# A change to a kernel

A Trainium2 kernel in raw Bass. Each change is traced through the code before it is run; then its result is given, and at the end why.

## The inputs

From the reference program:

~~~python
kernel_name = 'mk_perceiver_d1_seqx_r8_4116b9'
~~~

The reference program's inputs, by name, type and shape:

~~~text
x: float32 [4, 128, 128]
ctx_1024: float32 [4, 2048, 128]
mask_BxS2_bf1: bool [4, 2048]
L0_xattn_ln1_s: float32 [128]
L0_xattn_ln1_b: float32 [128]
L0_xattn_lnc_s: float32 [128]
L0_xattn_lnc_b: float32 [128]
L0_xattn_Wq: float32 [128, 1024]
L0_xattn_Wkv: float32 [128, 2048]
L0_xattn_null_kv: float32 [2, 64]
L0_xattn_Wo: float32 [1024, 128]
L0_xattn_lno_s: float32 [128]
L0_xattn_lno_b: float32 [128]
L0_attn_Wq: float32 [128, 128]
L0_attn_bq: float32 [128]
L0_attn_Wk: float32 [128, 128]
L0_attn_bk: float32 [128]
L0_attn_Wv: float32 [128, 128]
L0_attn_bv: float32 [128]
L0_attn_Wo: float32 [128, 128]
L0_attn_norm_w: float32 [8]
L0_ffn_ln_g: float32 [128]
L0_ffn_ln_b: float32 [128]
L0_ffn_attn_w: float32 [128, 128]
L0_ffn_attn_b: float32 [128]
L0_ffn_gate_w: float32 [128, 8]
L0_ffn_w1: float32 [8, 128, 512]
L0_ffn_b1: float32 [8, 512]
L0_ffn_w2: float32 [8, 512, 128]
L0_ffn_b2: float32 [8, 128]
L0_ffn_next_w: float32 [128, 128]
L0_ffn_next_b: float32 [128]
~~~

## The kernel

This version passes the check below. Parts that the changes do not touch are left out, as marked.

~~~python
from contextlib import ExitStack
import numpy as np
import concourse.bass as bass
from concourse import mybir
ALU = mybir.AluOpType
ACT = mybir.ActivationFunctionType
AX_X = mybir.AxisListType.X
F32 = mybir.dt.float32
F16 = mybir.dt.float16
U8 = mybir.dt.uint8
P = 128
B = 4
NCTX = 2048
JT = NCTX // P
NT = B * JT
# ... lines 16 to 26 left out
WSCALE = 64.0
# ... lines 28 to 32 left out
R_BQKV, R_NEXTB, R_LNOS, R_LNOB, R_NW = 0, 3 * P, 4 * P, 5 * P, 6 * P
NROW = R_NW + D2
M_AW, M_NEXT, M_ATTN = 0, 4, 5
def build(nc, x, ctx_in, mask, Wq, Wkv, Wo, w1, w2, vectors, spread, squares, rope, out):
    with ExitStack() as ctx:
# ... lines 38 to 40 left out
        def S(name):
            if name not in sems:
                sems[name] = ctx.enter_context(nc.semaphore(name))
            return sems[name]
        cx = sb("cx", [P, NT, P])
        cs = sb("cs", [P, 3, 4, JT, P], F16)
        qh = sb("qh", [P, NHEADS * P], F16)
        ql = sb("ql", [P, NHEADS * P], F16)
        pw = sb("pw", [P, 4, UK])
        ph = sb("ph", [P, 2, NCTX], F16)
        pl = sb("pl", [P, 2, NCTX], F16)
        ring = sb("ring", [P, 6144])
        pT = ring[:, :].bitcast(F16).rearrange("p (s w t q) -> p s w t q", s=3, w=2, t=JT)
# ... lines 54 to 74 left out
        w_parts = [cxf[:, 2048 * k:2048 * (k + 1)].bitcast(F16) for k in range(4)]
# ... lines 76 to 81 left out
        mless = sb("mless", [P, NT])
# ... lines 83 to 85 left out
        causal = sb("causal", [P, P])
        ident16 = sb("ident16", [P, P], F16)
        awT = sb("awT", [P, 4 * P])
        rowb = sb("rowb", [P, NROW])
        bqkv, nextb = rowb[:, R_BQKV:R_NEXTB], rowb[:, R_NEXTB:R_LNOS]
        lnos, lnob, nw = rowb[:, R_LNOS:R_LNOB], rowb[:, R_LNOB:R_NW], rowb[:, R_NW:NROW]
        late_w = sb("late_w", [P, 2, P])
        nextw, attnw = late_w[:, 0, :], late_w[:, 1, :]
# ... lines 94 to 118 left out
        mv_b = sb("mv_b", [P, B, JT, 2])
# ... lines 120 to 127 left out
        ps = ctx.enter_context(nc.psum_tensor("ps", [P, 8, 512], F32))
# ... lines 129 to 142 left out
        st = st_flat.bitcast(F16).rearrange("p (b s h c) -> p b s h c", b=B, s=2, h=H2)
        patt = [stage[:, k] for k in range(4)] + [pw[:, k, :] for k in range(2)]
        PATT = (0, 1, 2, 5, 4, 3, 0, 1)
        hb = pw[:, 0:2].rearrange("p a n -> p (a n)")
        hg = pw[:, 2:4].rearrange("p a n -> p (a n)")
        zT = phf[:, 0:512]
        w3, wh, x2 = (four(phf[:, 512 * k:512 * (k + 1)]) for k in range(1, 4))
        wnT, xaT, yT = plf[:, 0:512], plf[:, 512:1024], plf[:, 1536:2048]
        xah, xal = plf[:, 1024:1280].bitcast(F16), plf[:, 1280:1536].bitcast(F16)
        hgh, hgl = ring[:, 2048:3072].bitcast(F16), ring[:, 3072:4096].bitcast(F16)
        fg, fin = (four(ring[:, 512 * k:512 * (k + 1)]) for k in range(2))
        nm2 = sb("nm2", [P, B])
        b1_row = sb("b1_row", [8, 4, P])
        b1_pick = xnT[0:8, 0:256].bitcast(F16)
        b1_hi = xnT[0:8, 256:512].bitcast(F16).rearrange("p (c n) -> p c n", c=4)
        b1_lo = [m[0:8, :].bitcast(F16).rearrange("p (c n) -> p c n", c=2) for m in (dmat, lmat)]
        def stT(b):
            flat = (qhf, qlf)[b // 2][:, 2048 + 512 * (b % 2):2560 + 512 * (b % 2)]
            return flat.bitcast(F16).rearrange("p (s g n) -> p s g n", s=2, g=4)
        ST_BANK = (0, 1, 4, 2)
        S2 = (1, 2, 0, 1, 0, 1, 0, 1)
        Z_BANK = 5
# ... lines 165 to 171 stand in the diff
        def scores2_of(hb_):
            return psf[:, 1024 * S2[hb_]:1024 * S2[hb_] + 1024]
        def by_parity(banks):
            return banks.rearrange("p (o j n) -> p o j n", o=2, n=P)
        def of_head(flat, h):
            return flat.rearrange("p (b h n) -> p h b n", b=B, h=H)[:, h]
        def o_bank(h):
            return 6 + h % 2
        def spare_bank(i):
            return 6 + (i + 1) % 2
        def region(unit):
            return REGION[unit % 2 if unit < 8 else (unit + 1) % 3]
        TURNS = (12, 13, 14, 15, 25, 27, 29, 31, 41, 43, 45, 47)
        NORMS = {1: {7: (0, 4), 8: (4, 8), 9: (8, 12), 10: (12, 16)},
                 2: {20: (0, 3), 21: (3, 6), 22: (6, 8), 24: (8, 11), 25: (11, 14), 26: (14, 16)},
                 3: {36: (0, 3), 37: (3, 6), 38: (6, 8), 40: (8, 11), 41: (11, 14), 42: (14, 16)}}
        ROOTS = {1: (5, 7), 2: (18, 19), 3: (34, 35)}
        CASTS = {1: (9, 11), 2: (23, 27), 3: (39, 43)}
        NORMED = {1: (2, 4), 2: (7, 10), 3: (13, 16)}
        def raw_of(k):
# ... lines 192 to 199 left out
        T, V, A, G = nc.tensor, nc.vector, nc.scalar, nc.gpsimd
# ... lines 201 to 205 left out
        def _(sp):
# ... lines 207 to 213 left out
            sp.dma_start(rowb[:, :], spread.partition_broadcast(P)).then_inc(S("row_in"), 16)
# ... lines 215 to 228 left out
            def load_weights(n):
# ... lines 230 to 237 left out
                dst = raw_of(k)[:, 512 * half:512 * half + 512]
                if k < 4:
                    sp.dma_start(dst, w1[n]).then_inc(S(f"w_in{k % 4}"), 16)
                else:
                    sp.dma_start(dst.rearrange("p (t n) -> p t n", t=FT),
# ... lines 243 to 256 left out
        def _(gp):
# ... lines 258 to 267 left out
            step(G.memset(causal[:, :], 1.0))
            G.affine_select(out=causal[:, :], in_=causal[:, :], compare_op=ALU.is_ge, fill=0.0,
                            base=0, pattern=[[1, P]], channel_multiplier=-1).then_inc(S("causal"), 1)
# ... lines 271 to 276 left out
            G.tensor_scalar(wkT[:, :, 0:1], wkT[:, :, 0:1], -1.0, nk4[:, 0:1], op0=ALU.mult, op1=ALU.add).then_inc(S("wkT_ready"), 1)
            gp.wait_ge(S("ctx_in0b"), 16)
            gp.wait_ge(S("c_scale"), 1)
            for t in range(14, JT):
                last = G.tensor_scalar(cx[:, t, :], cx[:, t, :], mv[:, t, 0:1], rmask[:, t:t + 1],
                                       op0=ALU.subtract, op1=ALU.mult)
            last.then_inc(S("c0_norm_gp"), 1)
            for k in range(2):
                gp.wait_ge(S("c0_hi1"), k + 1)
                tiles = slice(8 + 4 * k, 12 + 4 * k)
                G.tensor_tensor(c_of(0, 1)[:, tiles, 1:P], cx[:, tiles, 1:P], c_of(0, 0)[:, tiles, 1:P],
                                ALU.subtract).then_inc(S("c0_lo1"), 1)
# ... lines 289 to 292 left out
            def low_parts(i):
                if i >= 2:
                    gp.wait_ge(S(f"plT{i % 2}"), 16 * (i // 2))
                for half in range(2):
# ... lines 297 to 299 left out
                    G.tensor_tensor(pl[:, i % 2, keys], pw[:, unit % 4, :], ph[:, i % 2, keys],
                                    ALU.subtract).then_inc(S("pl_ready"), 1)
            def ln_root(b, half):
# ... lines 303 to 305 left out
                step(G.tensor_tensor(part, part, mcol[:, b * JT + 8 * half:b * JT + 8 * half + 8], ALU.mult))
                shift = ln_col[:, b, 1, 8 * half:8 * half + 8]
                G.tensor_tensor(shift, shift, part, ALU.mult).then_inc(S("ln_cols"), 1)
            def norm_rs(name, g, e):
                b, w = columns(g, 1), GROUPS[g][1] - GROUPS[g][0]
                gp.wait_ge(S(name + "_var"), g + 1)
                step(G.tensor_scalar(rs2[:, b], mv2[:, b, 1], 1.0, e, op0=ALU.mult, op1=ALU.add))
                G.tensor_tensor(rs2[:, b], rs2[:, b], mhalf[:, 0:w], ALU.pow).then_inc(S(name + "_rs"), 1)
            def cross_part(g):
# ... lines 315 to 320 left out
                for k in range(2):
                    G.tensor_tensor(c3[:, :, k::2], q3[:, :, 1 - k::2],
                                    sinw[:, k::2].unsqueeze(1).to_broadcast([P, q3.shape[1], 4]), ALU.mult).then_inc(S("cross"), 1)
            def weight_lo_gp(n_):
# ... lines 325 to 328 left out
                G.tensor_tensor(lo[:, part], raw_of(k)[:, part], hi[:, part], ALU.subtract).then_inc(S("w_lo_gp"), 1)
# ... lines 330 to 384 left out
        def _(act):
# ... lines 386 to 390 left out
            def root(name, dst, src, e, scale=1.0):
                act.wait_ge(S(name + "_var"), 1)
                A.activation(dst, src, ACT.Sqrt, bias=eps[:, e:e + 1], scale=scale).then_inc(S(name + "_sd"), 1)
            root("x", sd2[:, :], mv2[:, :, 1], 3, 1.0 + 1e-6)
            act.wait_ge(S("wqT_mm"), 1)
            A.activation(wqT, PAIR4.rearrange("p (t n) -> p t n", t=HT), ACT.Copy).then_inc(S("wqT_ready"), 1)
            act.wait_ge(S("xnT_mm"), 1)
            A.activation(xnT[:, :], ps[:, 6, :], ACT.Identity, bias=col[:, V_LN1B:V_LN1B + 1],
                         scale=col[:, V_LN1S:V_LN1S + 1]).then_inc(S("xnT_ready"), 1)
            act.wait_ge(S("wkT_mm"), 1)
            A.activation(wkT.rearrange("p t d -> p (t d)"), SC[0], ACT.Copy, scale=QSCALE).then_inc(S("wkT_raw"), 1)
# ... lines 402 to 406 left out
            A.activation(absorb[:, 0, 1:P], even[:, 0, 1:P], ACT.Copy).then_inc(S("absorb0"), 1)
            act.wait_ge(S("c_scale"), 1)
            def norm_first(t0, t1):
                for t in range(t0, t1):
                    last = A.activation(cx[:, t, :], cx[:, t, :], ACT.Identity, bias=nmr[:, t:t + 1], scale=rmask[:, t:t + 1])
                last.then_inc(S("c0_normed"), 1)
            def cast_first(count, t0, t1):
                act.wait_ge(S("c0_normed"), count)
                A.activation(c_of(0, 0)[:, t0:t1, 1:P], cx[:, t0:t1, 1:P], ACT.Copy).then_inc(S("c0_hi1"), 1)
# ... lines 416 to 426 left out
            A.activation(null3[:, 0], even[:, :, 0], ACT.Copy).then_inc(S("nullm"), 1)
            A.activation(null3[:, 1], odd[:, :, 0], ACT.Copy).then_inc(S("nullm"), 1)
            A.activation(absorb[:, 1, 1:P], odd[:, 0, 1:P], ACT.Copy).then_inc(S("absorb1"), 1)
            act.wait_ge(S("turn0_mm"), 2)
            A.activation(c_of(0, 2)[:, JT // 2:, :].rearrange("p t d -> p (t d)"), ps[:, 0, :].bitcast(F16),
                         ACT.Copy).then_inc(S("turn0_act"), 1)
            A.activation(absorb4[:, 0, 1:, 1:P], even[:, 1:, 1:P], ACT.Copy).then_inc(S("absorb_rest"), 1)
            A.activation(absorb4[:, 1, 1:, 1:P], odd[:, 1:, 1:P], ACT.Copy).then_inc(S("absorb_rest"), 1)
# ... lines 435 to 437 left out
            def value_output(k, banks):
                act.wait_ge(S("wvo_mm"), k + 1)
                A.activation(wvo[:, k * 8:(k + 1) * 8, 0:P].rearrange("p (j o) n -> p o j n", o=2),
                             by_parity(banks), ACT.Copy).then_inc(S("wvo_ready"), 1)
            def exps(i):
# ... lines 443 to 451 left out
                for half in range(2):
# ... lines 453 to 456 left out
                    A.activation(ph[:, i % 2, half * UK:(half + 1) * UK], pw[:, unit % 4, :], ACT.Copy).then_inc(S("ph_ready"), 1)
# ... lines 458 to 460 left out
            def norm_tiles(b, t0, t1):
                if t0 in (0, 8):
                    act.wait_ge(S("ln_cols"), 2 * (b - 1) + t0 // 8 + 1)
                for t in range(t0, t1):
                    at = b * JT + t
                    last = A.activation(cx[:, at, :], cx[:, at, :], ACT.Identity, bias=ln_col[:, b, 1, t:t + 1],
                                        scale=ln_col[:, b, 0, t:t + 1])
                last.then_inc(S("c_normed"), 1)
            def hi_tiles(b, half):
# ... lines 470 to 476 left out
                A.activation(c_of(b, 0)[:, t0:t0 + 8, 1:P], cx[:, tiles, 1:P], ACT.Copy).then_inc(S("c_cast"), 1)
                A.activation(c_of(b, 0)[:, t0:t0 + 8, 0:1], mless[:, tiles].unsqueeze(2), ACT.Copy).then_inc(S("c_cast"), 1)
            def den_column(b):
# ... lines 480 to 483 left out
                A.activation(c_of(b, 0)[:, :, 0:1], mcol[:, b * JT:(b + 1) * JT].unsqueeze(2), ACT.Copy).then_inc(S("c_den"), 1)
            def weight_scale(k):
                act.wait_ge(S(f"w_in{k % 4}"), 32 * (k // 4 + 1))
                A.activation(raw_of(k), raw_of(k), ACT.Copy, scale=WSCALE).then_inc(S("w_scaled"), 1)
            def weight_hi(k):
                act.wait_ge(S(f"w_in{k % 4}"), 32 * (k // 4 + 1))
                if k < 6:
                    act.wait_ge(S("c_sub"), 4 * (k // 2 + 1))
# ... lines 492 to 496 left out
                A.activation(split_of(k)[0], raw_of(k), ACT.Copy, scale=1.0 if k >= 2 else WSCALE).then_inc(S("w_hi"), 1)
# ... lines 498 to 503 left out
            def root_rms(g):
                act.wait_ge(S("rms_var"), g + 1)
                v = rms[:, columns(g, 2 * H2)]
                A.activation(v, v, ACT.Sqrt, bias=eps[:, 2:3], scale=1.0 / D2).then_inc(S("rms_sd"), 1)
            def one_over_rms(g):
                act.wait_ge(S("rms_var"), g + 1)
                v = rms[:, columns(g, 2 * H2)]
                A.activation(v, v, ACT.Ln, bias=eps[:, 2:3], scale=1.0 / D2).then_inc(S("rms_ln"), 1)
                act.wait_ge(S("rms_ln"), 1)
                A.activation(v, v, ACT.Exp, scale=-0.5).then_inc(S("rms_sd"), 1)
            def second_copies(g):
                act.wait_ge(S("st_hi"), g + 1)
                b2 = columns(g, 1)
                A.activation(st[:, b2, 0, :, 2 * D2:3 * D2], st[:, b2, 0, :, 0:D2], ACT.Copy).then_inc(S("st_copy"), 1)
                A.activation(st[:, b2, 1, :, D2:2 * D2], st[:, b2, 1, :, 0:D2], ACT.Copy).then_inc(S("st_copy"), 1)
            def values(g):
# ... lines 520 to 524 left out
                for k in range(4):
                    A.activation(vz5[:, b2, :, k * (32 + D2):k * (32 + D2) + D2],
                                 v5[:, b2, :, k, :], ACT.Copy).then_inc(S("vz_ready"), 1)
            def square_pattern(hb_):
                act.wait_ge(S("s2_mm"), hb_ + 1)
                A.activation(patt[PATT[hb_]], scores2_of(hb_), ACT.Square, scale=wm[:, 2:3]).then_inc(S("squared"), 1)
            def square_half(hb_, k):
# ... lines 532 to 539 left out
                A.activation(patt[PATT[hb_]][:, cols], src, ACT.Square, scale=wm[:, 2:3]).then_inc(S("squared"), 1)
            def late_root(name, count, dst, b, e, scale=1.0):
                act.wait_ge(S(name + "_var"), count)
                A.activation(dst[:, b], mv2[:, b, 1], ACT.Sqrt, bias=eps[:, e:e + 1], scale=scale).then_inc(S("late_sd"), 1)
            for i in range(NHEADS):
                exps(i)
                if i % 4 == 3 and i < NHEADS - 1:
                    null_exps(i - 3, i + 1)
                elif i >= NHEADS - 2:
                    null_exps(NHEADS - 4 if i < NHEADS - 1 else i, i + 1)
                if i == 1:
                    value_output(0, PAIR6)
                elif i == 2:
                    value_output(1, PAIR6)
                if i in (0, 14, 30, 46):
                    den_column((0, 14, 30, 46).index(i))
                for b, when in NORMS.items():
                    if i in when:
                        norm_tiles(b, *when[i])
                for b, when in CASTS.items():
                    if i in when:
                        hi_tiles(b, when.index(i))
                if i in (29, 33, 45, 47, 49, 53):
                    weight_scale(2 + (29, 33, 45, 47, 49, 53).index(i))
                elif i in (14, 16, 31, 34, 46, 48, 51, 55):
                    weight_hi((14, 16, 31, 34, 46, 48, 51, 55).index(i))
                if i == 19:
# ... lines 567 to 572 stand in the diff
                    one_over_rms(0)
                elif i == 59:
                    values(0)
                elif i == 60:
                    squares_of(1)
                elif i == 61:
                    second_copies(0)
                elif i == 62:
                    values(1)
            root_rms(1)
            act.wait_ge(S("wm_ready"), 1)
            act.wait_ge(S("w_lo_gp"), 10)
            square_pattern(0)
            square_pattern(1)
            square_pattern(2)
            second_copies(1)
            square_pattern(3)
            act.wait_ge(S("stT_mm"), 3)
            A.activation(stT(2).rearrange("p s g n -> p (s g n)"), ps[:, ST_BANK[2], :].bitcast(F16),
                         ACT.Copy).then_inc(S("stT2"), 1)
# ... lines 593 to 598 left out
            root_rms(2)
            act.wait_ge(S("z_mm"), 6)
            A.activation(zT[:, 0:3 * P], ps[:, Z_BANK, 0:3 * P], ACT.Copy).then_inc(S("zT_ready"), 1)
            second_copies(2)
            values(2)
            for hb_ in (6, 7):
                square_half(hb_, 0)
                square_half(hb_, 1)
            late_root("x2", 1, sd3, slice(0, 3), 4, 1.0 + 1e-5)
            late_root("x2", 1, sd2, slice(0, 3), 0)
            act.wait_ge(S("z_mm"), 8)
            A.activation(zT[:, 3 * P:4 * P], ps[:, Z_BANK, 3 * P:4 * P], ACT.Copy).then_inc(S("zT_ready"), 1)
            act.wait_ge(S("w3_cols"), 1)
            for b in range(3):
                A.activation(w3[:, b, :], x2[:, b, :], ACT.Identity, bias=nm2[:, b:b + 1],
                             scale=rs2[:, b:b + 1]).then_inc(S("w3_ready"), 1)
            late_root("x2", 2, sd3, slice(3, 4), 4, 1.0 + 1e-5)
            late_root("x2", 2, sd2, slice(3, 4), 0)
            act.wait_ge(S("xaT_mm"), 1)
            A.activation(turned_of(xah, 0), XA[0].rearrange("p (m n) -> p m n", m=2), ACT.Identity,
# ... lines 619 to 630 stand in the diff
            def step(ins):
                n[0] += 1
                ins.then_inc(S("dve_step"), 1)
            def settle():
                dve.wait_ge(S("dve_step"), n[0])
            def done(ins, name, c=1):
                ins.then_inc(S(name), 1)
                dve.wait_ge(S(name), c)
            def moments(src, name, tiles=range(B)):
                for t in tiles:
                    step(V.bn_stats(stats2[:, t, :], src[:, t, :]))
                settle()
                for t in tiles:
                    step(V.bn_aggr(mv2[:, t, :], stats2[:, t, :]))
                settle()
                dve.sem_inc(S(name + "_var"), 1)
            def late_one_over(dst, src, b, count):
                dve.wait_ge(S("late_sd"), count)
                step(V.reciprocal(dst[:, b], src[:, b]))
                settle()
            def one_over(dst, src, name):
                dve.wait_ge(S(name + "_sd"), 1)
                step(V.reciprocal(dst[:, :], src[:, :]))
                settle()
            def normalise(dst, src, r, ready, tiles=range(B)):
                for t in tiles:
                    V.tensor_scalar(dst[:, t, :], src[:, t, :], mv2[:, t, 0:1], r[:, t:t + 1],
                                    op0=ALU.subtract, op1=ALU.mult).then_inc(S(ready), 1)
                dve.wait_ge(S(ready), tiles[-1] + 1)
            for i, e in enumerate((1e-5, 1e-6, float(np.finfo(np.float32).eps), 1e-11, 1e-10)):
# ... lines 661 to 672 left out
            V.tensor_scalar(lmat[:, 1:P], dmat[:, 1:P], V_col(col, V_LNCS), None, op0=ALU.mult).then_inc(S("lmat"), 1)
            one_over(rs2, sd2, "x")
            normalise(xn, x_sb, rs2, "xn_ready")
            step(V.tensor_scalar(nk4[:, :], V_col(col, V_NK), QSCALE, None, op0=ALU.mult))
            V.tensor_scalar(nvb[:, :], ident[:, :], 0.0, V_col(col, V_NV), op0=ALU.mult, op1=ALU.add).then_inc(S("nvb"), 1)
# ... lines 678 to 696 left out
            step(V.tensor_scalar(mless[:, :], mcol[:, :], -1.0, None, op0=ALU.add))
            settle()
            step(V.tensor_copy(c_of(0, 0)[:, :, 0:1], mless[:, 0:JT].unsqueeze(2)))
# ... lines 700 to 702 left out
            step(V.tensor_tensor(rmask[:, :], rs[:, :], mcol[:, 0:JT], ALU.mult))
            settle()
            step(V.scalar_tensor_tensor(out=nmr[:, :], in0=mv[:, :, 0], scalar=-1.0, in1=rmask[:, :], op0=ALU.mult, op1=ALU.mult))
# ... lines 706 to 708 left out
            def turned_first(part, half, bank):
                V.tensor_copy(c_of(0, 2 + part)[:, 8 * half:8 * half + 8, :].rearrange("p t d -> p (t d)"),
                              ps[:, bank, :].bitcast(F16)).then_inc(S("turn0_dve"), 1)
            def query_lo(h, bank, c):
                dve.wait_ge(S("qh_act"), c + 1)
                V.scalar_tensor_tensor(out=of_head(ql[:, :], h), in0=four(ps[:, bank, :]), scalar=qbias[:, 0:1],
                                       in1=of_head(qh[:, :], h), op0=ALU.add, op1=ALU.subtract).then_inc(S("ql_ready"), 1)
            def query_both(h, bank):
# ... lines 717 to 719 left out
                V.scalar_tensor_tensor(out=of_head(ql[:, :], h), in0=four(ps[:, bank, :]), scalar=qbias[:, 0:1],
                                       in1=of_head(qh[:, :], h), op0=ALU.add, op1=ALU.subtract).then_inc(S("ql_ready"), 1)
            for t in range(JT // 2):
                step(V.tensor_scalar(cx[:, t, :], cx[:, t, :], mv[:, t, 0:1], rmask[:, t:t + 1], op0=ALU.subtract, op1=ALU.mult))
# ... lines 724 to 727 left out
            V.tensor_tensor(c_of(0, 1)[:, first8, 1:P], cx[:, first8, 1:P], c_of(0, 0)[:, first8, 1:P],
                            ALU.subtract).then_inc(S("c0_lo"), 1)
# ... lines 730 to 735 left out
            done(V.tensor_scalar(nneg[:, :], ps[:, 1, 0:NHEADS], -1.0, None, op0=ALU.mult), "nulls")
# ... lines 737 to 743 left out
            def ln_moments(b, half):
                settle()
                tiles = slice(8 * half, 8 * half + 8)
                for t in range(8 * half, 8 * half + 8):
                    step(V.bn_aggr(mv_b[:, b, t, :], stats_b[:, t, :]))
                settle()
                step(V.tensor_scalar(ln_col[:, b, 1, tiles], mv_b[:, b, tiles, 0], -1.0, None, op0=ALU.mult))
                V.tensor_scalar(ln_col[:, b, 0, tiles], mv_b[:, b, tiles, 1], 1e-6, None, op0=ALU.add).then_inc(S("ln_var"), 1)
            def lo_tiles(b, part):
                t0 = 4 * part
                dve.wait_ge(S("c_cast"), 4 * (b - 1) + 2 * (part // 2) + 2)
                if part == 0 and b < 3:
                    step(V.memset(c_of(b, 1)[:, :, 0:1], 0.0))
                V.tensor_tensor(c_of(b, 1)[:, t0:t0 + 4, 1:P], cx[:, b * JT + t0:b * JT + t0 + 4, 1:P],
                                c_of(b, 0)[:, t0:t0 + 4, 1:P], ALU.subtract).then_inc(S("c_sub"), 1)
            def turned_out(n, bank):
                b, part, t0 = 1 + n // 4, 2 + n % 2, n // 2 % 2 * 8
                dve.wait_ge(S("turn_mm"), n + 1)
                V.tensor_copy(c_of(b, part)[:, t0:t0 + 8, :].rearrange("p t d -> p (t d)"),
                              ps[:, bank, :].bitcast(F16)).then_inc(S("turned"), 1)
            def weight_lo(k, half):
# ... lines 765 to 767 left out
                V.scalar_tensor_tensor(out=lo[:, part], in0=raw_of(k)[:, part], scalar=WSCALE, in1=hi[:, part],
                                       op0=ALU.mult, op1=ALU.subtract).then_inc(S("w_lo"), 1)
# ... lines 770 to 779 left out
            def null_args(h0, h1):
                dve.wait_ge(S("m_ready"), h1)
                for h in range(h0, h1):
                    V.tensor_scalar(pnull[:, h:h + 1], negm[:, h:h + 1], nneg[:, h:h + 1], None,
                                    op0=ALU.subtract).then_inc(S("null_arg"), 1)
# ... lines 785 to 791 left out
            def add_head(h):
# ... lines 793 to 803 left out
                V.scalar_tensor_tensor(out=y3[:, b, :], in0=zh[:, 0:P], scalar=rden[:, h:h + 1],
                                       in1=y3[:, b, :] if h % H else c0[:, :], op0=ALU.mult,
# ... lines 806 to 809 left out
            def out_scaled(t):
                step(V.scalar_tensor_tensor(out=yh[:, t, :], in0=y3[:, t, :], scalar=mv2[:, t, 0:1], in1=lnos,
                                            op0=ALU.subtract, op1=ALU.mult))
            def residual(tiles):
                settle()
                for t in tiles:
                    step(V.scalar_tensor_tensor(out=x1[:, t, :], in0=yh[:, t, :], scalar=rs2[:, t:t + 1], in1=xb[:, t, :],
                                                op0=ALU.mult, op1=ALU.add))
# ... lines 818 to 827 left out
            def rope_tables():
# ... lines 829 to 834 left out
                done(V.tensor_scalar(wm[:, 2:3], wm[:, 0:1], wm[:, 0:1], 1.0 / D2, op0=ALU.mult, op1=ALU.mult), "wm_ready")
                settle()
                step(V.tensor_scalar(cosw[:, :], nw, wm[:, 1:2], None, op0=ALU.mult))
                settle()
                step(V.tensor_tensor(sinw[:, 0::2], rp[:, 8:16:2], cosw[:, 1::2], ALU.mult))
                step(V.tensor_tensor(sinw[:, 1::2], rp[:, 9:16:2], cosw[:, 0::2], ALU.mult))
                settle()
                done(V.tensor_tensor(cosw[:, :], rp[:, 0:8], cosw[:, :], ALU.mult), "rope_ready")
            def rotated(g):
                return qk_r[:, columns(g, 2 * P)].rearrange("p (m d) -> p m d", d=D2)
            def projected(g, bank):
# ... lines 846 to 848 left out
                done(V.tensor_tensor(q.rearrange("p (b n) -> p b n", b=k),
                                     ps[:, bank, 0:2 * P * k].rearrange("p (b n) -> p b n", b=k),
                                     bqkv[:, 0:2 * P].unsqueeze(1).to_broadcast([P, k, 2 * P]), ALU.add), "qkv_ready", g + 1)
            def values_out(g, part):
                k = len(batches(g))
                dve.wait_ge(S("val_mm"), g + 1)
                V.tensor_tensor(val[:, columns(g, P)].rearrange("p (b n) -> p b n", b=k),
                                part.rearrange("p (b n) -> p b n", b=k),
                                bqkv[:, 2 * P:3 * P].unsqueeze(1).to_broadcast([P, k, P]), ALU.add).then_inc(S("val_ready"), 1)
            def rope_cos(g):
                rr = rotated(g)
                q = qk[:, columns(g, 2 * P)]
                step(V.tensor_tensor(rr, q.rearrange("p (m d) -> p m d", d=D2),
                                     cosw[:, :].unsqueeze(1).to_broadcast(list(rr.shape)), ALU.mult))
# ... lines 863 to 873 left out
            def rope_sum(g):
# ... lines 875 to 881 left out
                step(V.tensor_tensor(rr, rr, r.unsqueeze(2).to_broadcast(list(rr.shape)), ALU.mult))
# ... lines 883 to 887 left out
            def rope_low(g, k):
# ... lines 889 to 893 left out
                V.tensor_tensor(s5[:, :, k, :, at:at + D2], r5[:, :, k], s5[:, :, k, :, 0:D2],
                                ALU.subtract).then_inc(S("st_lo"), 1)
            def parts_out(b):
                dve.wait_ge(S("stT_mm"), b + 1)
                V.tensor_copy(stT(b).rearrange("p s g n -> p (s g n)"),
                              ps[:, ST_BANK[b], :].bitcast(F16)).then_inc(S(f"stT{b}"), 1)
# ... lines 900 to 906 left out
            def between(i):
# ... lines 908 to 914 left out
                if i in (30, 36):
                    b0 = 0 if i == 30 else 2
                    dve.wait_ge(S("row_in"), 16)
                    step(V.tensor_tensor(xb[:, b0:b0 + 2, :], x_sb[:, b0:b0 + 2, :],
                                         lnob.unsqueeze(1).to_broadcast([P, 2, P]), ALU.add))
                elif i == 14:
                    rope_tables()
                elif i in (20, 21):
                    k = i - 20
                    dve.wait_ge(S("p32_ready"), 2 * 20 + 1)
                    step(V.scalar_tensor_tensor(out=b1_lo[k], in0=b1_row[:, 2 * k:2 * k + 2, :], scalar=WSCALE,
                                                in1=b1_hi[:, 2 * k:2 * k + 2, :], op0=ALU.mult, op1=ALU.subtract))
                elif i == 38:
                    out_moments(0)
                elif i in (39, 42):
                    out_scaled(0 if i == 39 else 1)
                if i == 43:
                    dve.wait_ge(S("y_rs"), 1)
                    residual((0,))
                elif i == 44:
                    residual((1,))
                elif i == 46:
                    residual_moments(0)
                elif i == 48:
                    dve.wait_ge(S("x1_rs"), 1)
                    normalise(u, x1, rs2, "u_ready", (0,))
                elif i == 49:
                    normalise(u, x1, rs2, "u_ready", (1,))
                elif i == 50:
                    keep_sum(0)
                elif i == 51:
                    out_moments(1)
                elif i == 52:
# ... lines 948 to 953 stand in the diff
                    residual_moments(1)
                elif i == 55:
                    rope_squares(0)
                elif i == 56:
                    rope_cross(0)
                elif i == 57:
                    dve.wait_ge(S("x1_rs"), 2)
                    normalise(u, x1, rs2, "u_ready", batches(1))
                elif i == 58:
                    rope_sum(0)
                elif i == 59:
                    rope_high(0)
                    keep_sum(1)
                elif i == 60:
                    rope_low(0, 0)
                elif i == 61:
                    rope_cos(1)
                elif i == 62:
                    rope_low(0, 1)
                if i in LOW_WEIGHTS:
                    weight_lo(LOW_WEIGHTS.index(i) // 2, LOW_WEIGHTS.index(i) % 2)
            for i in range(NHEADS):
# ... lines 976 to 1000 left out
                if i == 0:
# ... lines 1002 to 1005 left out
                    V.tensor_scalar(wvT[:, :, 0:1], wvT[:, :, 0:1], V_col(col, V_NV), None,
                                    op0=ALU.subtract).then_inc(S("wvT_ready"), 1)
# ... lines 1008 to 1019 left out
            def turned_last(half):
                dve.wait_ge(S("last_mm"), half + 1)
                V.tensor_copy(pT[:, (NHEADS - 1) % 3, 1, 8 * half:8 * half + 8, :].rearrange("p t q -> p (t q)"),
                              ps[:, 4 + half, :].bitcast(F16)).then_inc(S("last_turned"), 1)
            def masked():
                dve.wait_ge(S("s2_mm"), 8)
                dve.wait_ge(S("z_mm"), 2)
                dve.wait_ge(S("causal"), 1)
                for k in range(2):
                    cols = slice(512 * k, 512 * k + 512)
                    V.tensor_tensor(patt[PATT[7]][:, cols].rearrange("p (h q) -> p h q", h=4),
                                    scores2_of(7)[:, cols].rearrange("p (h q) -> p h q", h=4),
                                    causal[:, :].unsqueeze(1).to_broadcast([P, 4, P]), ALU.mult).then_inc(S("masked"), 1)
# ... lines 1033 to 1077 left out
            V.scalar_tensor_tensor(out=nm2[:, first], in0=mv2[:, first, 0], scalar=-1.0, in1=rs2[:, first], op0=ALU.mult,
                                   op1=ALU.mult).then_inc(S("w3_cols"), 1)
            normalise(wh, x2, rs3, "wh_ready", range(3))
            dve.wait_ge(S("zo_mm"), 2)
            step(V.tensor_tensor(x2[:, 3], ps[:, Z_BANK, 0:P], x1u[:, 3], ALU.add))
            settle()
            moments(x2, "x2", (3,))
            def widened(o):
                dve.wait_ge(S("whT_mm"), o + 1)
                V.tensor_scalar(turned_of(wnT, o), turned_of(ps[:, 7, :], o), V_col(col, V_G), V_col(col, V_B), op0=ALU.mult,
                                op1=ALU.add).then_inc(S("wnT_ready"), 1)
            def attn_low(o):
                dve.wait_ge(S("xah_ready"), o + 1)
                V.scalar_tensor_tensor(out=turned_of(xal, o), in0=XA[o].rearrange("p (m n) -> p m n", m=2),
                                       scalar=V_col(col, V_AB), in1=turned_of(xah, o), op0=ALU.add,
                                       op1=ALU.subtract).then_inc(S("xal_ready"), 1)
            widened(0)
            late_one_over(rs3, sd3, last, 5)
            late_one_over(rs2, sd2, last, 6)
            for dst, r, name in ((wh, rs3, "wh_ready"), (w3, rs2, "w3_last")):
                V.tensor_scalar(dst[:, 3, :], x2[:, 3, :], mv2[:, 3, 0:1], r[:, 3:4], op0=ALU.subtract,
                                op1=ALU.mult).then_inc(S(name), 1)
            attn_low(0)
            widened(1)
            dve.wait_ge(S("xaT_mm"), 2)
            done(V.tensor_scalar(turned_of(xah, 1), XA[1].rearrange("p (m n) -> p m n", m=2), V_col(col, V_AB), None,
# ... lines 1104 to 1111 stand in the diff
                                hgh[:, c * 512:(c + 1) * 512], ALU.subtract).then_inc(S("hgl_ready"), 1)
            def expert_out(o):
                dve.wait_ge(S("y_mm"), o + 1)
                src = ps[:, Y_BANK[o], :]
                b2c = col[:, V_B2 + 4 * o:V_B2 + 4 * o + 4].unsqueeze(2).to_broadcast([P, 4, TE])
                for m in range(2):
                    step(V.scalar_tensor_tensor(out=yT.rearrange("p (m o e t) -> p m o e t", m=2, o=2, e=4)[:, m, o],
                                                in0=src[:, 0:4 * 2 * TE].rearrange("p (e m t) -> p m e t", m=2, e=4)[:, m],
                                                scalar=1.0 / WSCALE, in1=b2c, op0=ALU.mult, op1=ALU.add))
                settle()
                dve.sem_inc(S("yT_ready"), 1)
            def last_sum(o):
                dve.wait_ge(S("fg_ready"), o + 1)
                V.tensor_tensor(fin[:, o::2], fg[:, o::2], x2[:, o::2], ALU.add).then_inc(S("fin"), 1)
            for c in range(4):
                gelu_lo(c)
            expert_out(0)
            expert_out(1)
            last_sum(0)
            last_sum(1)
        @block.tensor
        def _(pe):
            def mm(o, a, b_, start=True, stop=True, **k):
                return T.matmul(o, a, b_, start=start, stop=stop, **k)
# ... lines 1136 to 1138 left out
            def keep_busy(count, bank=3):
                for _ in range(count):
                    mm(ps[:, bank, 0:P], ident16[:, :], ident16[:, :])
# ... lines 1142 to 1154 left out
            for t in range(HT):
                last = mm(SC[0][:, t * P:(t + 1) * P], wkv[:, t * P:(t + 1) * P], lmat[:, :])
# ... lines 1157 to 1161 left out
            for odd in range(2):
                r = slice(odd * DH, (odd + 1) * DH)
                for h in range(odd, H, 2):
                    last = mm(by_parity(psf[:, 2048:4096])[:, odd, h // 2, :], wqT[r, h // 2, :], wkT[r, h // 2, :])
                last.then_inc(S("absorb_mm"), 1)
            def query(h, bank):
                mm(ps[:, bank, :], absorb[:, h, :], xnT[:, :]).then_inc(S("g_mm"), 1)
            def turn_first(part, half, bank):
                for t in range(8):
                    last = T.transpose(ps[:, bank, :].bitcast(F16)[:, t * P:(t + 1) * P],
                                       c_of(0, part)[:, 8 * half + t, :], ident16[:, :])
                last.then_inc(S("turn0_mm"), 1)
            def value_transposed():
                pe.wait_ge(S("wv_in"), 16)
                pe.wait_ge(S("absorb_rest"), 2)
                for t in range(HT):
                    last = mm(PAIR6[:, t * P:(t + 1) * P], wkv[:, (HT + t) * P:(HT + t + 1) * P], lmat[:, :])
                last.then_inc(S("wvT_mm"), 1)
            def value_output(k, banks):
# ... lines 1181 to 1185 left out
                for odd in range(2):
                    r = slice(odd * DH, (odd + 1) * DH)
                    for h in range(odd, 8, 2):
                        t = (k * 8 + h) // 2
                        last = mm(by_parity(banks)[:, odd, h // 2, :], wvT[r, t, :], wo[r, t, :])
# ... lines 1191 to 1202 left out
            for b in range(B):
                last = mm(ps[:, 1, b * H:(b + 1) * H], xnT[:, b * P:(b + 1) * P], nullm[:, :])
# ... lines 1205 to 1210 left out
            def turn_tiles(n, bank):
                b, part, half = 1 + n // 4, n % 2, n // 2 % 2
                t0 = 8 * half
                if part == 0:
                    pe.wait_ge(S("c_cast"), 4 * (b - 1) + 2 * half + 2)
                else:
                    pe.wait_ge(S("c_sub"), 4 * (b - 1) + 2 * half + 2)
                for t in range(8):
                    last = T.transpose(ps[:, bank, :].bitcast(F16)[:, t * P:(t + 1) * P],
                                       c_of(b, part)[:, t0 + t, :], ident16[:, :])
                last.then_inc(S("turn_mm"), 1)
            def scores(i):
# ... lines 1223 to 1231 left out
                for half in range(2):
# ... lines 1233 to 1242 left out
                    for kk, (a, cT) in enumerate(((qh, hT), (ql, hT), (qh, lT))):
                        for c in range(2):
                            keys = half * UK + c * 512
                            last = mm(region(unit)[:, c * 512:(c + 1) * 512], a[:, q], cT[:, keys:keys + 512],
                                      start=kk == 0, stop=kk == 2)
                    last.then_inc(S("s_mm"), 1)
            def average_hi(h):
# ... lines 1250 to 1256 left out
                mm(out_, c_of(b, 0)[:, 0, :], pT[:, s, 0, 0, :], start=True, stop=False)
                for t in range(JT):
                    mm(ps[:, o_bank(h), P:2 * P], c_of(b, 1)[:, t, :], pT[:, s, 0, t, :], start=False, stop=False)
            def average_lo(h):
# ... lines 1261 to 1265 left out
                mm(ps[:, o_bank(h), P:2 * P], c_of(b, 0)[:, 0, :], pT[:, s, 1, 0, :], start=False, stop=False)
                for t in range(1, JT):
                    last = mm(ps[:, o_bank(h), 0:2 * P].rearrange("p (w q) -> p w q", w=2), c_of(b, 0)[:, t, :],
                              pT[:, s, :, t, :], start=False, stop=t == JT - 1)
                last.then_inc(S("o_mm"), 1)
            def to_output(h):
                pe.wait_ge(S("o_out"), h + 1)
                mm(ps[:, o_bank(h), 2 * P:3 * P + 1], osb[:, h % 2, :], wvo[:, h % H, :]).then_inc(S("zh_mm"), 1)
            def tokens_T(g, bank):
                for k, b in enumerate(batches(g)):
# ... lines 1276 to 1278 left out
            def project(g, bank):
                pe.wait_ge(S("uT_ready"), g + 1)
                for k, b in enumerate(batches(g)):
                    last = mm(ps[:, bank, k * 2 * P:(k + 1) * 2 * P], uT[:, b * P:(b + 1) * P], awT[:, 0:2 * P])
                last.then_inc(S("qkv_mm"), 1)
            def project_values(g, part):
                for k, b in enumerate(batches(g)):
                    last = mm(part[:, k * P:(k + 1) * P], uT[:, b * P:(b + 1) * P], awT[:, 2 * P:3 * P])
                last.then_inc(S("val_mm"), 1)
            for i in range(NHEADS):
# ... lines 1289 to 1326 left out
                else:
# ... lines 1328 to 1351 left out
                    if i == 3:
# ... lines 1353 to 1355 left out
                        mm(ps[:, 5, 0:P], nvb[:, :], wo_sum[:, 0, :]).then_inc(S("c0_mm"), 1)
            def parts_T(b):
                for s_ in range(2):
                    for q4 in range(4):
                        at = (s_ * 4 + q4) * P
                        last = T.transpose(ps[:, ST_BANK[b], :].bitcast(F16)[:, at:at + P],
                                           st[:, b, s_, 4 * q4:4 * q4 + 4, :].rearrange("p h c -> p (h c)"), ident16[:, :])
                last.then_inc(S("stT_mm"), 1)
            def scores2(hb_):
# ... lines 1365 to 1369 left out
                for q4 in range(4):
                    for jl in range(2):
                        j = hb_ % 2 * 2 + jl
                        r = slice(32 * j, 32 * j + 32)
                        last = mm(ps[:, 2 * S2[hb_] + jl, q4 * P:(q4 + 1) * P], stT(b)[r, 1, q4, :], stT(b)[r, 0, q4, :],
                                  tile_position=(32 * j, 0))
                last.then_inc(S("s2_mm"), 1)
            def weighted(hb_):
# ... lines 1378 to 1382 left out
                for jl in range(2):
# ... lines 1384 to 1387 left out
                    for q4 in range(4):
                        j = 2 * half + jl
                        vcol = b * 512 + (q4 * 4 + j) * 32
                        last = mm(ps[32 * q4:32 * q4 + 32, Z_BANK, b * P:(b + 1) * P], vz[:, vcol:vcol + 32],
                                  patt[PATT[hb_]][:, (jl * 4 + q4) * P:(jl * 4 + q4 + 1) * P], start=j == 0, stop=j == 3)
                last.then_inc(S("z_mm"), 1)
            def attn_out(tiles, bank, at, count):
                pe.wait_ge(S("zT_ready"), count)
                for k, b in enumerate(tiles):
                    last = mm(ps[:, bank, at + k * P:at + (k + 1) * P], zT[:, b * P:(b + 1) * P], awT[:, 3 * P:4 * P])
                last.then_inc(S("zo_mm"), 1)
            def wide_T(tiles, bank, at):
                for k, b in enumerate(tiles):
# ... lines 1401 to 1403 left out
            def expert_norm(o):
                for m in range(2):
# ... lines 1406 to 1410 left out
                    mm(XA[o][:, m * P:(m + 1) * P], w3[:, b, :], ident[:, :], start=m == 0, stop=False)
            def expert_in(o):
                pe.wait_ge(S("wnT_ready"), o + 1)
                mm(XA[o].rearrange("p (m n) -> p m n", m=2), attnw, turned_of(wnT, o), start=False).then_inc(S("xaT_mm"), 1)
            xah5, xal5 = (v.rearrange("p (m o e t) -> p m o e t", m=2, o=2, e=4) for v in (xah, xal))
            def hidden_bias(c):
                mm(ps[:, H_BANK[c], :], b1_hi[:, c, :], b1_pick, stop=False)
                mm(ps[:, H_BANK[c], :], b1_lo[c // 2][:, c % 2, :], b1_pick, start=False, stop=False)
            def first_layer(e, bank):
                for t in range(FT):
                    k = e * FT + t
                    w_hi, w_lo = expert_tile(0, e, t)
                    for n, (wt, xt) in enumerate(((w_hi, xah5), (w_hi, xal5), (w_lo, xah5))):
                        last = mm(ps[:, bank, k % 8 * 64:(k % 8 + 1) * 64], wt, xt[:, :, e // 4, e % 4, :],
                                  start=False, stop=e % 2 == 1 and t == FT - 1 and n == 2)
                if e % 2:
                    last.then_inc(S("h_mm"), 1)
            def second_layer(e, bank):
                if e % 2 == 0:
                    pe.wait_ge(S("hgl_ready"), e // 2 + 1)
                at = e % 4 * 2 * TE
                for t in range(FT):
                    k = e * FT + t
                    w_hi, w_lo = expert_tile(4, e, t)
                    for n, (wt, ht) in enumerate(((w_hi, hgh), (w_hi, hgl), (w_lo, hgh))):
                        last = mm(ps[:, bank, at:at + 2 * TE], wt, ht[:, k * 64:(k + 1) * 64],
                                  start=t == 0 and n == 0, stop=t == FT - 1 and n == 2)
                if e % 4 == 3:
                    last.then_inc(S("y_mm"), 1)
            def next_layer(o):
# ... lines 1441 to 1451 stand in the diff
                    last = T.transpose(ps[:, 4 + half, :].bitcast(F16)[:, t * P:(t + 1) * P],
                                       pl[:, (NHEADS - 1) % 2, (8 * half + t) * P:(8 * half + t + 1) * P], ident16[:, :])
                last.then_inc(S("last_mm"), 1)
            def keep_busy(count, bank):
                for _ in range(count):
                    mm(ps[:, bank, 0:P], ident16[:, :], ident16[:, :])
            pe.wait_ge(S("p32_ready"), UNITS - 2)
            pe.wait_ge(S("st_lo"), 2)
            pe.wait_ge(S("st_copy"), 2)
            pe.wait_ge(S("ident16"), 1)
            parts_T(0)
            parts_T(1)
            to_output(60)
            average_hi(61)
            average_lo(61)
            pe.wait_ge(S("p32_ready"), UNITS)
            scores2(0)
            scores2(1)
            pe.wait_ge(S("stT1"), 1)
            scores2(2)
# ... lines 1472 to 1504 left out
            keep_busy(9, 7)
            pe.wait_ge(S("st_lo"), 6)
            pe.wait_ge(S("st_copy"), 6)
            parts_T(3)
            keep_busy(10, 7)
            scores2(6)
            scores2(7)
            keep_busy(17, 7)
            pe.wait_ge(S("masked"), 2)
            hidden_bias(1)
            weighted(6)
            weighted(7)
            hidden_bias(2)
            attn_out(last_, Z_BANK, 0, 2)
            keep_busy(4, 7)
            wide_T(first, 7, 0)
            pe.wait_ge(S("row_in"), 16)
            next_bias(0)
            expert_norm(0)
            expert_in(0)
# ... lines 1525 to 1545 stand in the diff
_X, _A, _F = "L0_xattn_", "L0_attn_", "L0_ffn_"
def _layout(inputs):
    def get(name):
        return np.ascontiguousarray(inputs[name])
    nk, nv = get(_X + "null_kv")
    vectors = [get(_X + "ln1_s"), get(_X + "ln1_b"), get(_X + "lnc_s"), get(_X + "lnc_b"), get(_F + "ln_g"),
               get(_F + "ln_b"), get(_F + "attn_b"), np.concatenate([nk, nk]), np.concatenate([nv, nv])]
    vectors = np.concatenate([np.stack(vectors), get(_F + "b1").reshape(-1, P), get(_F + "b2")])
    spread = np.concatenate([get(_A + "bq"), get(_A + "bk"), get(_A + "bv"), get(_F + "next_b"), get(_X + "lno_s"),
                             get(_X + "lno_b"), get(_A + "norm_w")])[None]
    squares = np.stack([get(_A + "Wq"), get(_A + "Wk"), get(_A + "Wv"), get(_A + "Wo"), get(_F + "next_w"),
                        get(_F + "attn_w")])
    return {"x": get("x"), "ctx": get("ctx_1024"), "mask": get("mask_BxS2_bf1").view(np.uint8), "Wq": get(_X + "Wq"),
            "Wkv": get(_X + "Wkv"), "Wo": get(_X + "Wo"), "w1": get(_F + "w1"), "w2": get(_F + "w2"),
            "vectors": vectors, "spread": spread, "squares": squares, "rope": _rope_constants()}
def _rope_constants():
    inv = (1.0 / np.float32(10000.0) ** (np.arange(0, D2, 2, dtype=np.float32) / np.float32(D2))).astype(np.float32)
    freqs = np.outer(np.arange(P, dtype=np.float32), inv).astype(np.float32)
    emb = np.concatenate([freqs, freqs], -1)
    sign = np.tile(np.array([-1.0, 1.0], np.float32), D2 // 2)
    return np.concatenate([np.cos(emb), np.sin(emb) * sign], -1).astype(np.float32)
# ... lines 1567 to 1578 left out
~~~

## The check

Each version is built for the chip and then run in the instruction-level simulator with its race detector on. The run must end, and the outputs must be finite and agree with the reference within bounds. A version can fail by a data race, a semaphore race, a deadlock, NaN or inf, wrong values, a read of memory that it has not written, or a refusal by the build. The simulator fills memory that was never written with NaN and refuses most reads of bytes that still belong to an earlier tile.

## Change 1, to the kernel above

~~~diff
--- before.py
+++ after.py
@@ -165,7 +165,10 @@
         H_BANK = (4, 2, 3, 0)
         Y_BANK = (6, 7)
         def next_of(o):
-            return ps[:, 1 if o == 0 else 6, 2 * P:4 * P]
+            return (ps[:, 1, 2 * P:4 * P] if o == 0 else ps[:, H_BANK[0], 0:2 * P]).rearrange("p (m n) -> p m n", m=2)
+        mv_row = mv_b[0:1, :, :, :].rearrange("p b t k -> p (b t k)")
+        nb_ones, nb_hi = mv_row[:, 0:P // 2].bitcast(F16), mv_row[:, P // 2:P].bitcast(F16)
+        nb_lo = mless[0:1, :].bitcast(F16)
         def turned_of(flat, o):
             return flat.rearrange("p (m o n) -> p o m n", m=2, o=2)[:, o]
         XA = (ps[:, 6, 0:2 * P], ps[:, Z_BANK, P:3 * P])
@@ -567,6 +570,11 @@
                     act.wait_ge(S("late_in"), 3 * 16)
                     act.wait_ge(S("g_mm"), H)
                     A.activation(b1_hi, b1_row[:, :, :], ACT.Copy, scale=WSCALE).then_inc(S("b1_hi"), 1)
+                if i == 50:
+                    act.wait_ge(S("row_in"), 16)
+                    act.wait_ge(S("causal"), 1)
+                    A.activation(nb_ones, causal[0:1, :], ACT.Copy, scale=1.0 / WSCALE)
+                    A.activation(nb_hi, nextb[0:1, :], ACT.Copy, scale=WSCALE).then_inc(S("b1_hi"), 1)
                 if i == 53:
                     squares_of(0)
                 elif i == 56:
@@ -619,12 +627,12 @@
                          bias=col[:, V_AB:V_AB + 1]).then_inc(S("xah_ready"), 1)
             for c in range(4):
                 act.wait_ge(S("h_mm"), c + 1)
-                for dst in (hgh, hg) if c % 2 == 0 else (hg,):
+                for dst in (hg, hgh) if c % 2 else (hg,):
                     A.activation(dst[:, c * 512:(c + 1) * 512], ps[:, H_BANK[c], :], ACT.Gelu,
                                  scale=1.0 / WSCALE).then_inc(S("hg_ready"), 1)
             for o in range(2):
                 act.wait_ge(S("fo_mm"), o + 1)
-                A.activation(fg[:, o::2], next_of(o).rearrange("p (b n) -> p b n", b=2), ACT.Gelu).then_inc(S("fg_ready"), 1)
+                A.activation(fg[:, o::2], next_of(o), ACT.Gelu).then_inc(S("fg_ready"), 1)
         @block.vector
         def _(dve):
             n = [0]
@@ -948,6 +956,10 @@
                     out_scaled(2)
                 elif i == 53:
                     rope_cos(0)
+                    dve.wait_ge(S("b1_hi"), 2)
+                    dve.wait_ge(S("c_cast"), 12)
+                    V.scalar_tensor_tensor(out=nb_lo, in0=nextb[0:1, :], scalar=WSCALE, in1=nb_hi, op0=ALU.mult,
+                                           op1=ALU.subtract).then_inc(S("c_sub"), 1)
                 elif i == 54:
                     dve.wait_ge(S("y_rs"), 2)
                     residual(batches(1))
@@ -1104,8 +1116,8 @@
                                  op0=ALU.add), "xah_ready", 2)
             attn_low(1)
             def gelu_lo(c):
-                dve.wait_ge(S("hg_ready"), (2, 3, 5, 6)[c])
-                if c % 2:
+                dve.wait_ge(S("hg_ready"), (1, 3, 4, 6)[c])
+                if c % 2 == 0:
                     step(V.tensor_copy(hgh[:, c * 512:(c + 1) * 512], hg[:, c * 512:(c + 1) * 512]))
                     settle()
                 V.tensor_tensor(hgl[:, c * 512:(c + 1) * 512], hg[:, c * 512:(c + 1) * 512],
@@ -1441,11 +1453,11 @@
                 pe.wait_ge(S("yT_ready"), o + 1)
                 for m in range(2):
                     b = 2 * m + o
-                    last = mm(next_of(o)[:, m * P:(m + 1) * P], yT[:, b * P:(b + 1) * P], nextw, start=False, stop=m == 1)
+                    last = mm(next_of(o)[:, m], yT[:, b * P:(b + 1) * P], nextw, start=False, stop=m == 1)
                 last.then_inc(S("fo_mm"), 1)
             def next_bias(o):
-                for m in range(2):
-                    mm(next_of(o)[:, m * P:(m + 1) * P], causal[0:1, :], nextb[0:1, :], start=m == 0, stop=False)
+                for k, row in enumerate((nb_hi, nb_lo)):
+                    mm(next_of(o), nb_ones, row.unsqueeze(1).to_broadcast([1, 2, P]), start=k == 0, stop=False)
             def turn_last(half):
                 pe.wait_ge(S("pl_ready"), UNITS - 1 + half)
                 for t in range(8):
@@ -1525,21 +1537,22 @@
             wide_T(last_, 7, 3 * P)
             hidden_bias(3)
             expert_norm(1)
+            expert_in(1)
             pe.wait_ge(S("w_lo"), 4)
             pe.wait_ge(S("w_lo_gp"), 12)
             pe.wait_ge(S("xal_ready"), 1)
             first_layer(0, H_BANK[0])
             first_layer(1, H_BANK[0])
-            expert_in(1)
             first_layer(2, H_BANK[1])
             first_layer(3, H_BANK[1])
+            pe.wait_ge(S("hg_ready"), 1)
+            next_bias(1)
             pe.wait_ge(S("xal_ready"), 2)
             for e in range(4, 8):
                 first_layer(e, H_BANK[e // 2])
             for e in range(8):
                 second_layer(e, Y_BANK[e // 4])
             next_layer(0)
-            next_bias(1)
             next_layer(1)
 def V_col(col, i):
     return col[:, i:i + 1]
~~~

### Trace

1. Hunks in order.
   - Hunk 1: `next_of(o)` becomes 3-D, and o=1 moves from bank 6 columns 256:512 to bank `H_BANK[0]`=4 columns 0:256. New names: `nb_ones` and `nb_hi` on row 0 of `mv_b`, and `nb_lo` on row 0 of `mless`.
   - Hunk 2: Scalar at i=50 writes `nb_ones` and `nb_hi`, and increments `b1_hi`.
   - Hunk 3: the Gelu destination order changes with the parity of c, and `fg` reads the 3-D `next_of`.
   - Hunk 4: Vector at i=53 waits on `b1_hi` 2 and `c_cast` 12, writes `nb_lo`, and increments `c_sub`.
   - Hunk 5: `gelu_lo` gets new counts and the other parity.
   - Hunk 6: `next_layer` indexes `[:, m]`, and `next_bias` becomes two f16 matmuls.
   - Hunk 7: `expert_in(1)` moves up, and `next_bias(1)` moves up behind `hg_ready` 1.

2. Shapes. `mv_b` is [P, 4, 16, 2] F32, so row 0 has 128 words. `mv_row[:, 0:64].bitcast(F16)` gives 128 halves, and so does 64:128. `mless` is [P, 64] F32, so row 0 also gives 128 halves. `causal[0:1, :]` and `nextb[0:1, :]` are 128 wide. All start on partition 0 in SBUF. The matmul has a [1,128] f16 stationary operand, a [1,2,128] f16 moving operand with a zero step, and a [128,2,128] output of 256 fp32 inside one bank. All of these fit.

3. Values. Row 0 of `causal` comes from `pattern=[[1, P]]`, `channel_multiplier=-1`, `is_ge`: j − 0 ≥ 0 for every j, so all 128 entries are 1. `nb_ones` is 1/64, exact in f16. `nb_hi` = f16(64·nextb) and `nb_lo` = f16(64·nextb − nb_hi), so the two products add to nextb to about 22 bits. The bias keeps its value.

4. Does the write at i=50 hit `mv_b` while something still needs it? The last printed users are `ln_moments(3, 1)`, whose final instruction increments `ln_var`. `ln_root` then reaches `ln_cols`, and Scalar's `norm_tiles(3, 8, 11)` at i=40 waits for `ln_cols` 2·2+1+1 = 6. That precedes i=50 on Scalar's FIFO. The start of `ln_root` is left out, but its output multiplies columns that Vector finished at `ln_var`. The inputs `causal` and `nextb` have the printed waits `causal` 1 and `row_in` 16 directly above. Nothing printed reads `mv_b` as statistics after that.

5. Does `nb_lo` overwrite a live `mless`? Its late readers are the `hi_tiles` activations, two `c_cast` increments each. Three batches by two halves give 12, the last at i=43. `dve.wait_ge(S("c_cast"), 12)` therefore covers every one. Vector's own early reads, at the start, are long behind settles. The `b1_hi` wait of 2 is met only after both Scalar increments, i=19 and i=50, so `nb_hi` is complete, and `nb_ones` precedes it on the same FIFO. `nextb` is covered by Vector's own `row_in` wait at i=30.

6. Can the extra `c_sub` increment satisfy an old waiter early? `lo_tiles` gives 4 per batch, 12 in all. The largest printed waits are 12, in `turn_tiles` for b=3 (8+2+2) and in `weight_hi(4)` and `weight_hi(5)`. The `lo_tiles` call sites are left out. Still, `weight_hi(5)` runs on Scalar at i=48 and needs 12, and Vector's new wait needs Scalar's i=50, which lies after i=48. So Vector can issue its 13th increment only when 12 are already there. All are Vector's own. No wait can be met by the wrong increment.

7. Could the wait at Vector's i=53 make a cycle? Scalar's i=50 work needs `row_in`, `causal` and its own earlier iterations, none of which depend on Vector's i=53 work in the printed lines. The c_cast count was reached at i=43. Vector simply trails Scalar here.

8. `next_bias(0)` shows only `row_in` 16 as a wait. What orders it after `nb_lo`? The tensor queue earlier executes `pe.wait_ge(S("st_lo"), 2)` and later 6. The first two increments come from `rope_low(0, 0)` and `rope_low(0, 1)` at i=60 and i=62, after i=53 on Vector. The Trainium skill's PSUM page calls Vector's queue strict FIFO, and intermediate settles also separate them. Through Vector's `b1_hi` wait, the two Scalar writes are ordered as well. The missing direct wait is covered by this chain.

9. Gelu counts. The new order yields c=0: hg at 1; c=1: hg at 2, hgh at 3; c=2: hg at 4; c=3: hg at 5, hgh at 6. `gelu_lo` waits (1, 3, 4, 6). For c=0 and 2 Vector copies hg to hgh and settles; for c=1 and 3 Scalar's hgh is counted in. `hgl_ready` follows each, so `second_layer` for e=0, 2, 4, 6 (waits 1, 2, 3, 4) sees both halves. The counts and parities match.

10. Bank 4. `first_layer(0)` and `(1)` finish it and increment `h_mm` to 1; Scalar's c=0 Gelu reads the whole bank and increments `hg_ready` to 1. `pe.wait_ge(S("hg_ready"), 1)` stands before `next_bias(1)`, so the start matmul meets no reader. With c=0 now a single activation, count 1 really is the only read of bank 4. The PSUM page of the Trainium skill says a start clears the bits of the whole bank. Is any other open group there? `first_layer(2..7)` use banks 2, 3 and 0, and the second layer uses 6 and 7. None touches bank 4. `next_layer(1)` then accumulates in it, and Scalar reads it after `fo_mm` 2.

11. Could that wait hang? Scalar's c=0 Gelu needs `h_mm` 1, whose matmuls precede the wait, and before that `xaT_mm` 1 from `expert_in(0)`, earlier still.

12. `expert_in(1)` moved before `first_layer(0)`. It waits for `wnT_ready` 2 from `widened(1)`, behind `attn_low(0)`, which needs `xah_ready` 1 from Scalar after `xaT_mm` 1. `expert_norm(1)` is immediately before it and opens the bank 5 group. `wide_T(last_, ...)` has already been issued for `whT_mm` 2. Vector's write of `xah` half 1 does not overlap the half 0 that `first_layer(0..3)` reads. `xal_ready` 1 and 2 stay in front of their users, so no cycle and no overlap follow.

13. Bank 1 for `next_bias(0)`: the prior user `scores2(6)` (banks 0 and 1) has been squared before `weighted(6)`, issued earlier; this matches the order before the change. k=0 starts over both m blocks and k=1 accumulates. Both `next_layer` matmuls use `start=False`, and `[:, m]` is the same 128 columns. The fp32 matmuls add to PSUM fp32 after f16 ones, which the flags allow.

14. Weighing: no fault was found. The riskiest new access is the tensor read of `nb_lo` and `nb_hi` with no direct wait, closed by `pe.wait_ge(S("st_lo"), 2)` together with `dve.wait_ge(S("b1_hi"), 2)`. The second is the reuse of bank 4, closed by `pe.wait_ge(S("hg_ready"), 1)`. Residual doubt lies in left-out users of `mless` and `mv_b`. The forecast is that the version passes.

Verdict before the run: it passes the check (chance of passing: 87 in 100).

### Result

The version passed the check. It also gave the right result on a Trainium2 chip.

## Why change 1 passed

A near version failed with a data race:

~~~text
PsumBankConflict: PSUM bank conflict (core 0): PE WRITE(ps) and the earlier DVE READ(ps) both use PSUM bank 5, partitions 0-31, and nothing orders them: the earlier instruction is DVE instruction #934 and engine PE is only synchronized with DVE instructions through #932.
[cut]
~~~

From that version to this one:

~~~diff
--- before.py
+++ after.py
@@ -166,7 +166,5 @@
         Y_BANK = (6, 7)
         def next_of(o):
-            if o == 0:
-                return ps[:, 1, 2 * P:4 * P].rearrange("p (m n) -> p m n", m=2)
-            return ps[:, Z_BANK, :].rearrange("p (k n) -> p k n", k=4)[:, 0::3]
+            return (ps[:, 1, 2 * P:4 * P] if o == 0 else ps[:, H_BANK[0], 0:2 * P]).rearrange("p (m n) -> p m n", m=2)
         mv_row = mv_b[0:1, :, :, :].rearrange("p b t k -> p (b t k)")
         nb_ones, nb_hi = mv_row[:, 0:P // 2].bitcast(F16), mv_row[:, P // 2:P].bitcast(F16)
@@ -1460,5 +1458,5 @@
             def next_bias(o):
                 for k, row in enumerate((nb_hi, nb_lo)):
-                    mm(next_of(o), nb_ones, row.unsqueeze(1).to_broadcast([1, 2, P]), start=o == 0 and k == 0, stop=False)
+                    mm(next_of(o), nb_ones, row.unsqueeze(1).to_broadcast([1, 2, P]), start=k == 0, stop=False)
             def turn_last(half):
                 pe.wait_ge(S("pl_ready"), UNITS - 1 + half)
@@ -1540,12 +1538,13 @@
             hidden_bias(3)
             expert_norm(1)
+            expert_in(1)
             pe.wait_ge(S("w_lo"), 4)
             pe.wait_ge(S("w_lo_gp"), 12)
             pe.wait_ge(S("xal_ready"), 1)
-            expert_in(1)
             first_layer(0, H_BANK[0])
             first_layer(1, H_BANK[0])
             first_layer(2, H_BANK[1])
             first_layer(3, H_BANK[1])
+            pe.wait_ge(S("hg_ready"), 1)
             next_bias(1)
             pe.wait_ge(S("xal_ready"), 2)
~~~

The easiest place to break is the bank that `next_bias(1)` writes between `first_layer(3, H_BANK[1])` and the wait on `xal_ready` 2. Its target is now columns 0:256 of `H_BANK[0]`, bank 4. The reader of bank 4 there is Scalar's Gelu for c=0, now a single activation into `hg`, and `pe.wait_ge(S("hg_ready"), 1)` stands just before the write.

The near version sent this bias to `ps[:, Z_BANK, :]`, bank 5, at columns 0:128 and 384:512, with no wait after `expert_in(1)` and the layer calls that covers Vector's last reads of `XA[1]`, columns 128:384 of that bank. Those reads are the `tensor_scalar` into `turned_of(xah, 1)` and then `attn_low(1)`. They follow `widened(1)`, whose `wnT_ready` 2 the tensor engine does wait for. Likely #932 is `widened(1)` and #934 is `attn_low(1)`. `xal_ready` 2 is waited for only after the bias.

The rule is on the PSUM page and in the message: two engines on one bank and quadrant need an order even at disjoint columns. Per that page such a pair raises an error on silicon when the two accesses overlap in time; no chip run of the near version is shown.

The trace in hindsight. The forecast was right. Step 10 decided it: bank 4, one reader, `hg_ready` 1 in front of the start matmul. Step 9's counts, 1, 3, 4, 6, recount correctly.

For the `nb_lo` write of step 8, the order rests on Vector's in-order queue and the `st_lo` wait.

Steps 4, 5, 6 and 13 leaned on left-out lines: the start of `ln_root`, other users of `mless` and `mv_b`, the `lo_tiles` call sites, and the head of `weighted`. The pass settles those doubts for the simulator, and the chip run gave the right result.

To carry over. When an accumulation is moved to another PSUM bank, list every other engine's reads of that bank, at any column, and find the wait that orders the last of them before the new write.
